# A change to a kernel

A Trainium2 kernel in raw Bass. Each change is traced through the code before it is run; then its result is given, and at the end why.

## The inputs

From the reference program:

~~~python
kernel_name = 'mk_adaln_attn_ffn_d1_seqx_r4_a67d91'
~~~

The reference program's inputs, by name, type and shape:

~~~text
x: float32 [32, 64, 256]
fside_Bx8_0: float32 [32, 8]
condB_sharedgateprob: float32 [32]
itok_B_0_2: int32 [32]
L0_cond_Wg: float32 [8, 256, 1024]
L0_cond_Wu: float32 [8, 256, 1024]
L0_cond_Wd: float32 [8, 1024, 256]
L0_cond_Sg: float32 [256, 1024]
L0_cond_Su: float32 [256, 1024]
L0_cond_Sd: float32 [1024, 256]
L0_attn_W_qkv: float32 [256, 768]
L0_attn_b_qkv: float32 [768]
L0_attn_W_out: float32 [256, 256]
L0_attn_b_out: float32 [256]
L0_attn_w_sur: float32 [256]
L0_attn_b_sur: float32 []
L0_attn_threshold: float32 []
L0_cond2_wi: float32 [5, 256, 1024]
L0_cond2_wo: float32 [5, 1024, 256]
L0_cond2_swi: float32 [2, 256, 1024]
L0_cond2_swo: float32 [2, 1024, 256]
L0_cond2_g1: float32 [768, 256]
L0_cond2_g2: float32 [256, 3]
L0_ffn_ln1_w: float32 [256]
L0_ffn_ln1_b: float32 [256]
L0_ffn_ln2_w: float32 [256]
L0_ffn_ln2_b: float32 [256]
L0_ffn_conv_w: float32 [256, 1, 3]
L0_ffn_attn_w: float32 [256, 768]
L0_ffn_proj_w: float32 [256, 256]
L0_ffn_router_w: float32 [256, 4]
L0_ffn_expert_wv: float32 [4, 256, 2048]
L0_ffn_expert_proj: float32 [4, 1024, 256]
~~~

## The kernel

This version passes the check below. Parts that the changes do not touch are left out, as marked.

~~~python
import math
from contextlib import ExitStack
import numpy as np
import concourse.bass as bass
from concourse import mybir
F32 = mybir.dt.float32
F32R = mybir.dt.float32r
BF16 = mybir.dt.bfloat16
I32 = mybir.dt.int32
ALU = mybir.AluOpType
ACT = mybir.ActivationFunctionType
AX_X = mybir.AxisListType.X
P = 128
B, T, D = 32, 64, 256
N = B * T
KC = D // P
H, DH = 16, 16
F = 1024
FC = F // P
TW = 512
TT = N // TW
BT = TW // T
STEPS = TT * FC
NP = N // P
E_COND, E_TYPE, E_SHARED, E_MOE = 8, 5, 2, 4
SLOT = 256
HEAD = 2
LINE = 512
SLOTS = max((N + E_TYPE * (SLOT - T)) // SLOT, (N + E_MOE * (SLOT - 1)) // SLOT)
# ... lines 30 to 37 stand in the diff
    c[:, C_ID:C_ID + P] = np.eye(P)
    c[:, C_MEAN:C_MEAN + P] = 1.0 / D
    c[:, C_CAUSAL:C_CAUSAL + T] = np.where(np.arange(T)[None] <= (row % T)[:, None], 0.0, NEG)
    c[:, C_HEAD4:C_HEAD4 + H // 4] = (row % T // DH)[:, None] == np.arange(H // 4)[None]
    c[:, C_HALF:C_HALF + 2] = (row // T)[:, None] == np.arange(2)[None]
    inv = (1.0 / np.float32(10000.0) ** (np.arange(0, DH, 2, dtype=np.float32) / np.float32(DH))).astype(np.float32)
# ... lines 44 to 50 stand in the diff
    c[:, C_TWICE:C_TWICE + T] = (row % T)[:, None] == np.arange(T)[None]
    c[:, C_BLOCK:C_BLOCK + NP] = np.arange(NP) - NP
    c[:, C_PLACE] = row
    c[:, C_STEP:C_STEP + HALF_SLOTS + 1] = np.arange(HALF_SLOTS + 1) * (P / SLOT)
    c[:, C_WITHIN:C_WITHIN + P] = np.arange(P) / SLOT
    c[:, C_SPACE:C_SPACE + 2 * H] = np.repeat([-0.5, 0.5], H)
# ... lines 57 to 62 stand in the diff
def aligned(at):
    return (at + 31) // 32 * 32
def fill_line(nc, ctx, side=None):
    short = nc.sbuf_top % LINE if side else -aligned(nc.sbuf_base) % LINE
    if short:
        ctx.enter_context(nc.sbuf_tensor(f"fill_{aligned(nc.sbuf_base)}", [P, short // 4], F32, side=side))
class StageSemaphores:
    def __init__(self, nc, tag):
        self.nc, self.tag, self.held = nc, tag, []
    def __call__(self, name):
        self.held.append(self.nc.alloc_semaphore(name=f"{self.tag}_{name}"))
        return self.held[-1]
# ... lines 75 to 87 left out
class ExpertStage:
    def __init__(self, nc, ctx, tag, ups):
        self.up = ctx.enter_context(nc.sbuf_tensor(f"{tag}_stage_up", [P, ups, KC, F], F32))
# ... lines 91 to 115 left out
def paired_experts(nc, m, x, saved, stage, experts, hyp):
# ... lines 117 to 121 left out
    sem = StageSemaphores(nc, "cond")
# ... lines 123 to 127 left out
        sem(n) for n in ("t_made", "t_chain", "x_rounded", "x_lo_dve", "x_lo_pool", "zeroed"))
# ... lines 129 to 143 left out
    with ExitStack() as s:
        sb = lambda name, shape, dt=F32: s.enter_context(nc.sbuf_tensor(f"cond_{name}", shape, dt))
# ... lines 146 to 171 left out
        def sum_tasks(e, c, first, last, sums):
            if c < 2 and not first:
                sums(e, c + 2)
            elif c > 5 and not last:
                sums(e + 1, c - 6)
# ... lines 177 to 181 left out
        with nc.Block() as block:
            @block.sync
            def _(sp):
                sp.dma_start(m.const[:, 0:P], m.consts_dram[:, 0:P]).then_inc(ident_loaded, 16)
# ... lines 186 to 188 left out
                sp.dma_start(m.const[:, P:], m.consts_dram[:, P:]).then_inc(const_loaded, 16)
# ... lines 190 to 199 left out
                with sp.Fori(1, E - 1) as e:
                    load(e, experts(e))
                load(E - 1, experts(E - 1))
# ... lines 203 to 344 left out
            def _(act):
# ... lines 346 to 359 left out
                def sums(e, j):
# ... lines 361 to 630 left out
            def _(pool):
# ... lines 632 to 649 left out
                def sums(e, j):
# ... lines 651 to 696 left out
                def expert(e, first, last):
                    for c in range(CY):
                        raw_tasks(e, c, first, last, raws)
                        sum_tasks(e, c, first, last, sums)
# ... lines 701 to 787 left out
    sem = StageSemaphores(nc, tag)
# ... lines 789 to 797 left out
        sb = lambda name, shape, dt=F32: s.enter_context(nc.sbuf_tensor(f"{tag}_{name}", shape, dt))
# ... lines 799 to 1017 left out
class AttentionWeights:
    def __init__(self, nc, m, ctx, raw, tag, w_qkv, w_out, b_qkv=None, b_out=None, w_sur=None, side=None):
        sb = lambda name, shape, dt=F32: ctx.enter_context(nc.sbuf_tensor(f"{tag}_{name}", shape, dt, side=side))
# ... lines 1021 to 1026 left out
        if b_qkv is not None:
# ... lines 1028 to 1035 left out
            row = lambda name, n: sb(name, [P, n], F32R)
            self.vb_hi, self.vb_lo, self.vb_both, self.share = row("vb_hi", D), row("vb_lo", D), row("vb_both", D), row("share", P)
# ... lines 1038 to 1047 left out
    def round(self, act):
        act.wait_ge(self.loaded, 16 * len(self.loads))
        if self.biased:
            act.activation(self.share[:], self.m.const[:, C_ONE:C_ONE + 1].to_broadcast([P, P]), ACT.Copy, scale=2.0 / P)
# ... lines 1052 to 1060 left out
            sp.dma_start(dst, src, allow_slow_non_contiguous=True).then_inc(self.loaded, 16)
class Router:
    def __init__(self, nc, ctx, ln_w, ln_b, w_r, x_rows, table, sel):
        sb = lambda name, shape: ctx.enter_context(nc.sbuf_tensor(f"router_{name}", shape, F32))
        self.x_rows, self.table, self.sel = x_rows, table, sel
        self.w, self.b, self.wr = sb("w", [P, D]), sb("b", [P, D]), sb("wr", [P, KC, E_MOE])
        wide = lambda v: v.unsqueeze(0).to_broadcast([P, D])
        self.loads = [(self.w[:], wide(ln_w)), (self.b[:], wide(ln_b)), (self.wr[:], w_r.rearrange("(k p) e -> p k e", p=P))]
        self.loaded = ctx.enter_context(nc.semaphore("router_loaded"))
        fill_line(nc, ctx)
        self.res, self.x = sb("res", [P, 2, KC, P]), sb("x", [P, 2, D])
        self.stats, self.mean, self.rstd = sb("stats", [P, 2, 6]), sb("mean", [P, 2, 2]), sb("rstd", [P, 2])
# ... lines 1073 to 1097 stand in the diff
    return xT[:, c, both].rearrange("p (s t) -> p s t", t=T)[:, :, half]
def hyper_units(nc, m, tag, resT, qk, v_blk, space, spike, wo, bo, load_up, load_down):
    QK, GH, HP, VW, S = 2 * D, H // 4, H // 2, DH + 1, T // 2
    head4 = m.const[:, C_HEAD4:C_HEAD4 + GH]
    keys = (S, T)
    causal = [m.const[:, at:at + n].unsqueeze(1).to_broadcast([P, H, n]) for at, n in zip((C_FIRST, C_SECOND), keys)]
    lag = dict(turn=1, q_blk=1, k_blk=2, score=3, clamp=3, root_sq=3, root_ln=4, root=4, root_add=4, dist_ln=4,
               dist=5, mask=5, top=6, shift=5, prob=6, p_turn=7, p_take=7, mix=8, y=8, y_turn=8, y_take=9, out=9,
               add=9, stretch=1)
    order = dict(tensor='out mix score p_turn y_turn turn',
                 scalar='root_ln dist root p_take prob q_blk root_sq dist_ln',
                 vector='y_take k_blk add top stretch y clamp', gpsimd='mask root_add shift')
    last = max(lag.values())
    sem = StageSemaphores(nc, tag)
    stretched, turned, k_turned, q_taken, k_blocked = (
        sem(n) for n in ("stretched", "turned", "k_turned", "q_taken", "k_blocked"))
    scored, clamped, root_squared, root_logged, rooted = (
        sem(n) for n in ("scored", "clamped", "root_squared", "root_logged", "rooted"))
# ... lines 1116 to 1119 left out
    with ExitStack() as s2:
# ... lines 1121 to 1123 left out
        z, t, u = (sb2(n, [P, 2, H * T]) for n in ("z", "t", "u"))
        prob, pT = sb2("prob", [P, 2, H, T]), sb2("pT", [P, 2, HP, P])
        mx, rec = sb2("mx", [P, 2, H]), sb2("rec", [P, 2, H])
# ... lines 1127 to 1129 left out
        y_ps = m.bank[6][:, 0:H * VW]
        y_ps_h = y_ps.rearrange("p (h v) -> p h v", v=VW)
        yT_ps, o_ps = m.bank[7][:, 0:D], m.bank[7][:, D:2 * D]
        by_head = lambda a, q: a[:, 0:H * keys[q]].rearrange("p (h t) -> p h t", t=keys[q])
        halves = lambda a, q: a.rearrange("p a (h t) -> p a h t", t=keys[q])
        s_ps = [halves(m.ps[:, 2:4, 0:H // 2 * n], q) for q, n in enumerate(keys)]
        wide = lambda a, q: by_head(a[:, q], q)
# ... lines 1137 to 1139 left out
        def run(eng, name, phases):
            for it in range(NP + last):
                for ph in order[name].split():
                    if 0 <= it - lag[ph] < NP:
                        phases[ph](it - lag[ph], (it - lag[ph]) % 2)
        with nc.Block() as block:
# ... lines 1146 to 1151 left out
            def _(pe):
# ... lines 1153 to 1183 left out
                def mix(n, q):
                    pe.wait_ge(p_taken, n + 1)
                    wait(pe, y_scaled, n)
                    for hp in range(HP):
                        for sq in range(4):
                            row = slice(sq * S, (sq + 1) * S)
                            ins = pe.matmul(y_ps[row, hp * 2 * VW:(hp + 1) * 2 * VW], pT[:, q, hp, row],
# ... lines 1191 to 1221 left out
            def _(act):
                copy = lambda dst, src: act.activation(dst, src, ACT.Copy)
                def root_square(n, q):
                    act.wait_ge(clamped, n + 1)
                    wait(act, masked, n - 1)
                    act.activation(wide(t, q), wide(z, q), ACT.Square).then_inc(root_squared, 1)
                def root_log(n, q):
                    act.wait_ge(root_squared, n + 1)
                    act.activation(wide(t, q), wide(t, q), ACT.Ln, bias=m.minus_one[:]).then_inc(root_logged, 1)
                def root(n, q):
                    act.wait_ge(root_logged, n + 1)
                    act.activation(wide(t, q), wide(t, q), ACT.Exp, scale=0.5).then_inc(rooted, 1)
                def dist_log(n, q):
                    act.wait_ge(root_added, n + 1)
                    act.activation(wide(t, q), wide(z, q), ACT.Ln).then_inc(dist_logged, 1)
                def dist(n, q):
                    act.wait_ge(dist_logged, n + 1)
                    act.activation(wide(t, q), wide(t, q), ACT.Square, scale=0.5).then_inc(dist_done, 1)
                def exponential(n, q):
# ... lines 1241 to 1244 left out
                    act.activation(prob[:, q, :, 0:keys[q]], wide(u, q), ACT.Exp).then_inc(prob_done, 1)
# ... lines 1246 to 1253 left out
            def _(dve):
                def stretch(i, q):
                    wait(dve, turned, i - 1)
                    dve.tensor_tensor(x[:, q].rearrange("p (h d) -> p h d", d=DH), qk[:, i].rearrange("p (h d) -> p h d", d=DH),
                                      space[:, i].unsqueeze(2).to_broadcast([P, 2 * H, DH]), ALU.mult).then_inc(stretched, 1)
# ... lines 1259 to 1265 left out
                def clamp(n, q):
                    dve.wait_ge(scored, n + 1)
                    wait(dve, dist_logged, n - 1)
                    dve.tensor_scalar(halves(z[:, q, 0:H * keys[q]].rearrange("p (a n) -> p a n", a=2), q), s_ps[q], float(np.float32(1.0 + 1e-7)), None, ALU.max).then_inc(clamped, 1)
                def top(n, q):
                    dve.wait_ge(masked, n + 1)
                    wait(dve, shifted, n - 1)
                    dve.tensor_reduce(mx[:, q], wide(u, q), AX_X, ALU.max).then_inc(max_done, 1)
                def scale_y(n, q):
                    dve.wait_ge(mixed, n + 1)
                    wait(dve, y_scaled, n - 1)
                    dve.reciprocal(rec[:, q], y_ps_h[:, :, DH]).then_inc(rec_steps, 1)
                    dve.wait_ge(rec_steps, n + 1)
                    wait(dve, y_turned, n - 1)
                    dve.scalar_tensor_tensor(y[:, q].rearrange("p (h d) -> p h d", d=DH), y_ps_h[:, :, 0:DH], spike[:, n:n + 1],
                                             rec[:, q].unsqueeze(2).to_broadcast([P, H, DH]), ALU.mult, ALU.mult).then_inc(y_scaled, 1)
# ... lines 1282 to 1294 left out
            def _(pool):
                def root_add(n, q):
                    pool.wait_ge(rooted, n + 1)
                    pool.tensor_tensor(wide(z, q), wide(z, q), wide(t, q), ALU.add).then_inc(root_added, 1)
                def mask(n, q):
                    pool.wait_ge(dist_done, n + 1)
                    wait(pool, prob_done, n - 1)
                    pool.tensor_tensor(wide(u, q), causal[q], wide(t, q), ALU.subtract).then_inc(masked, 1)
                def shift(n, q):
                    pool.wait_ge(max_done, n + 1)
                    pool.tensor_tensor(wide(u, q), wide(u, q), mx[:, q].unsqueeze(2).to_broadcast([P, H, keys[q]]),
# ... lines 1306 to 1309 left out
def hyper_attention(nc, m, tag, srcT, resT, w, load_up, load_down):
    QK = 2 * D
    HP = H // 2
    VW = DH + 1
    SUB = TW // P
    half2 = m.const[:, C_HALF:C_HALF + 2]
    with ExitStack() as s:
        sb = lambda name, shape, dt=F32: s.enter_context(nc.sbuf_tensor(f"{tag}_{name}", shape, dt))
# ... lines 1318 to 1323 left out
        space = sb("space", [P, NP, 2 * H])
        sem = StageSemaphores(nc, tag + "_in")
# ... lines 1326 to 1332 left out
        with ExitStack() as s1:
# ... lines 1334 to 1340 left out
            r2, ln, root, inv, ep, en, sm, ser, below, cosh = (
                sb1(n, [P, NP, 2 * H]) for n in ("r2", "ln", "root", "inv", "ep", "en", "sm", "ser", "below", "cosh"))
            LINKS = 15
            qk_ps, v_ps = [m.bank[0], m.bank[1]], [m.bank[2][:, 0:D], m.bank[3][:, 0:D]]
            heads = lambda x: x.rearrange("p (h d) -> p h d", d=DH)
            with nc.Block() as block:
# ... lines 1347 to 1362 left out
                def _(pe):
                    pe.wait_ge(w.loaded, 16 * len(w.loads))
                    pe.wait_ge(w.ready, 1)
                    for i in range(NP):
# ... lines 1367 to 1369 left out
                        for ps, done, taken, cols in ((qk_ps, qk_done, qk_taken, slice(0, QK)),
# ... lines 1371 to 1374 left out
                            more = cols.start == QK
                            for k in range(KC):
                                for x, wx in ((src_hi, wq_hi), (src_hi, wq_lo), (src_lo, wq_hi)):
                                    ins = pe.matmul(ps[i % 2], x[:, q, k, t], wx[:, k, cols], start=(n == 0),
                                                    stop=(n == 3 * KC - 1 and not more))
                                    n += 1
                            if more:
# ... lines 1382 to 1385 left out
                    for i in range(NP):
                        for sq in range(4):
                            row, token = sq * T // 2, (i // 2 * 4 + sq) * T + i % 2 * T // 2
                            for k in range(KC):
                                ins = pe.matmul(m.bank[7][row:row + T // 2, i:i + 1], srcT[:, k, token:token + T // 2], ws[:, k:k + 1],
# ... lines 1391 to 1393 left out
                def _(act):
# ... lines 1395 to 1398 left out
                    def block_values(tt, h):
                        if h == 0:
                            act.wait_ge(v_doubled[tt % 2], 64 * (tt // 2 + (2 if tt == TT - 1 else 1)))
                        vo = v_blk[:, tt * SUB:(tt + 1) * SUB].rearrange("p i j g h v -> p (i j g) h v")[:, :, h, 0:DH]
                        vi = v_two[:, tt % 2].rearrange("p i j (g h d) -> p (i j g) h d", h=2, d=DH)[:, :, h]
# ... lines 1404 to 1420 left out
                    for rows, half in ((slice(0, P // 2), w.vb_hi), (slice(P // 2, P), w.vb_lo)):
                        act.activation(w.vb_both[rows], half[rows], ACT.Copy).then_inc(bias_joined, 1)
# ... lines 1423 to 1447 left out
                def _(dve):
# ... lines 1449 to 1463 left out
                    def space_norm(i):
                        dve.wait_ge(squared, i + 1)
                        x = heads(sq[:, i % 2])
                        dve.tensor_reduce(r2[:, i], x[:, :, 1:], AX_X, ALU.add).then_inc(made, 1)
                    def link(ins):
                        links[0] += 1
                        ins.then_inc(norm, 1)
                        dve.wait_ge(norm, links[0])
# ... lines 1472 to 1488 left out
                    def choose(at):
                        link(dve.scalar_tensor_tensor(ser[:, at], r2[:, at], 1.0, ser[:, at], ALU.is_lt, ALU.mult))
                        link(dve.tensor_tensor(ser[:, at], ser[:, at], sm[:, at], ALU.add))
                        link(dve.tensor_tensor(cosh[:, at], ep[:, at], en[:, at], ALU.add))
# ... lines 1493 to 1534 left out
def rotary(nc, m, srcT, src_at, resT, w, router, stored):
    tag = "rope"
    QK, GH = 2 * D, H // 4
# ... lines 1538 to 1546 left out
    order = dict(tensor="h_turn y_turn p_turn turn out mix route score",
# ... lines 1548 to 1552 left out
    sem = StageSemaphores(nc, tag)
# ... lines 1554 to 1565 left out
        sem(n) for n in ("x2_taken", "scaled", "weighed", "totalled", "lifted", "h_turned", "h_taken", "routed", "kept"))
    chosen, last_steps, last_lifted = sem("chosen"), sem("last_steps"), sem("last_lifted")
    with ExitStack() as s:
        sb = lambda name, shape, dt=F32: s.enter_context(nc.sbuf_tensor(f"{tag}_{name}", shape, dt))
# ... lines 1570 to 1587 left out
        heads = lambda a: a.rearrange("p (h d) -> p h d", d=DH)
# ... lines 1589 to 1592 left out
        y_ps = m.bank[6][:, 0:H * VW]
        y_ps_h = y_ps.rearrange("p (h v) -> p h v", v=VW)
        yT_ps, o_ps = m.bank[7][:, 0:D], m.bank[7][:, D:2 * D]
        hT_ps, lg_ps = m.bank[0][:, D:2 * D], m.bank[1][:, D:D + E_MOE]
        LATE = NP - (lag["keep"] - lag["aggr"]) - 1
        late_ps = m.bank[1][:, D + E_MOE:D + E_MOE * (NP - LATE + 1)]
# ... lines 1599 to 1607 left out
        def run(eng, name, phases, between=None):
            mine = order[name].split()
            def step(it, half, par):
                for ph in mine:
                    if not isinstance(it, int) or 0 <= it - lag[ph] < NP:
                        phases[ph](it - lag[ph], (par + lag[ph]) % 2, half + (par - lag[ph]) // 2)
# ... lines 1614 to 1618 left out
            with eng.Fori(first // 2, NP // 2) as half:
                for par in range(2):
                    step(half * 2 + par, half, par)
            for it in range(NP, NP + last):
                step(it, it // 2, it % 2)
        with nc.Block() as block:
            @block.sync
            def _(sp):
# ... lines 1627 to 1649 left out
                def bring_sum(i, q, nth):
                    wait(sp, out_done, i - 1)
                    sp.dma_start(router.res[:, q], resT[:, :, bass.ds(i * P, P)]).then_inc(sum_brought[q], 16)
                def bring_x(i, q, nth):
                    wait(sp, totalled, i - 1)
                    sp.dma_start(router.x[:, q], router.x_rows[bass.ds(i * P, P)]).then_inc(x_brought[q], 16)
                def store(i, q, nth):
                    sp.wait_ge(totalled, i + 1)
                    lifted_rows(sp, i)
                    sp.dma_start(router.table[bass.ds(i * P, P)], router.rows[:, q]).then_inc(stored[q], 16)
                router.load(sp)
# ... lines 1661 to 1672 left out
            def _(pe):
# ... lines 1674 to 1740 left out
                def out(i, q, nth):
# ... lines 1742 to 1746 left out
                    for c in range(KC):
                        ins = pe.matmul(o_ps[:, c * P:(c + 1) * P], router.res[:, q, c], m.ident, start=False, stop=(c == KC - 1))
                    ins.then_inc(out_done, 1)
                def h_turn(i, q, nth):
# ... lines 1751 to 1754 left out
                    for c in range(KC):
                        ins = pe.transpose(hT_ps[:, c * P:(c + 1) * P], router.rows[:, q, c * P:(c + 1) * P], m.ident)
                    ins.then_inc(h_turned, 1)
                def route(i, q, nth):
                    pe.wait_ge(h_taken, i + 1)
                    wait(pe, kept, LATE if late(i) else i)
                    lg = late_ps[:, (i - LATE) * E_MOE:(i - LATE + 1) * E_MOE] if late(i) else lg_ps
                    behind = i + lag["route"] - lag["turn"] + 1
                    wait(pe, k_blocked, behind if not isinstance(i, int) else min(behind, NP))
                    for c in range(KC):
                        if not isinstance(i, int) and c == KC - 1:
                            score_ready(i + lag["route"] - lag["score"])
                        ins = pe.matmul(lg, router.hT[:, q, c], router.wr[:, c], start=(c == 0), stop=(c == KC - 1))
# ... lines 1768 to 1780 left out
                pe.wait_ge(router.loaded, 16 * len(router.loads))
                run(pe, "tensor", dict(turn=turn, score=score, p_turn=p_turn, mix=mix, y_turn=y_turn, out=out, h_turn=h_turn, route=route))
            @block.scalar
            def _(act):
# ... lines 1785 to 1788 left out
                def block_values(tt, h):
                    if h == 0:
                        act.wait_ge(v_doubled[tt % 2], 64 * (tt // 2 + (2 if tt == TT - 1 else 1)))
                    vo = v_blk[:, tt * SUB:(tt + 1) * SUB].rearrange("p i j g h v -> p (i j g) h v")[:, :, h, 0:DH]
                    vi = v_two[:, tt % 2].rearrange("p i j (g h d) -> p (i j g) h d", h=2, d=DH)[:, :, h]
# ... lines 1794 to 1822 left out
                def take_x2(i, q, nth):
                    act.wait_ge(out_done, i + 1)
                    wait(act, scaled, i - 1)
                    act.activation(router.x2[:, q], o_ps, ACT.Copy).then_inc(x2_taken, 1)
                def inverse(i, q, nth):
                    act.wait_ge(averaged, i + 1)
                    wait(act, lifted, i - 1)
                    act.activation(router.rstd[:, q:q + 1], router.mean[:, q, 1:2], ACT.Ln, bias=router.eps[:]).then_inc(logged, 1)
                    act.wait_ge(logged, i + 1)
                    act.activation(router.rstd[:, q:q + 1], router.rstd[:, q:q + 1], ACT.Exp, scale=-0.5).then_inc(rstd_done, 1)
                def h_take(i, q, nth):
                    act.wait_ge(h_turned, i + 1)
                    wait(act, routed, i - 1)
                    act.activation(router.hT[:, q].rearrange("p c n -> p (c n)"), hT_ps, ACT.Copy).then_inc(h_taken, 1)
# ... lines 1837 to 1869 left out
            def _(dve):
# ... lines 1871 to 1876 left out
                def times_cos(i):
                    dve.wait_ge(qk_done, i + 1)
                    dve.wait_ge(copied, i + 1)
                    dve.tensor_tensor(heads(qk[:, i]), heads(qk_ps[i % 2]),
                                      m.const[:, C_COS:C_COS + DH].unsqueeze(1).to_broadcast([P, 2 * H, DH]),
# ... lines 1882 to 1893 left out
                def clamp(i, q, nth):
                    dve.wait_ge(scored, i + 1)
                    wait(dve, prob_done, i - 1)
                    dve.scalar_tensor_tensor(u[:, q], s_ps, DH ** -0.5, causal, ALU.mult, ALU.add).then_inc(masked, 1)
                def top(i, q, nth):
# ... lines 1899 to 1905 left out
                    dve.tensor_reduce(mx[:, q], u[:, q], AX_X, ALU.max).then_inc(max_done, 1)
                def scale_y(i, q, nth):
                    dve.wait_ge(mixed, i + 1)
                    wait(dve, y_scaled, i - 1)
                    dve.reciprocal(rec[:, q], y_ps_h[:, :, DH]).then_inc(rec_steps, 1)
                    dve.wait_ge(rec_steps, i + 1)
                    wait(dve, y_turned, i - 1)
                    dve.tensor_tensor(heads(y[:, q]), y_ps_h[:, :, 0:DH], rec[:, q].unsqueeze(2).to_broadcast([P, H, DH]),
                                      ALU.mult).then_inc(y_scaled, 1)
                def statistics(i, q, nth):
                    dve.wait_ge(x2_taken, i + 1)
                    dve.bn_stats(router.stats[:, q], router.x2[:, q]).then_inc(gathered, 1)
                def aggregate(i, q, nth):
# ... lines 1919 to 1922 left out
                    dve.bn_aggr(router.mean[:, q], router.stats[:, q]).then_inc(averaged, 1)
                def finish(i, q, nth):
# ... lines 1925 to 1929 left out
                    xn = router.xn[:, q]
                    dve.tensor_scalar(xn, router.x2[:, q], router.mean[:, q, 0:1], router.rstd[:, q:q + 1],
                                      ALU.subtract, ALU.mult).then_inc(last_steps, 1)
                    dve.wait_ge(last_steps, 1)
                    dve.tensor_tensor(xn, xn, router.w[:], ALU.mult).then_inc(last_steps, 1)
# ... lines 1935 to 1937 left out
                    dve.tensor_tensor(router.rows[:, q, 0:D], xn, router.b[:], ALU.add).then_inc(last_lifted, 1)
                def keep(i, q, nth):
# ... lines 1940 to 1942 left out
                    dve.tensor_copy(router.logits[:, bass.ds(i, 1)].rearrange("p o e -> p (o e)"), lg_ps).then_inc(kept, 1)
# ... lines 1944 to 1951 left out
                    elif i == 7:
                        split_src(3)
                    elif i == 10:
                        block_k(0, 0, 0)
                    elif i == 12:
                        clamp(0, 0, 0)
                        top(0, 0, 0)
                    elif i == 13:
                        block_k(1, 1, 0)
                run(dve, "vector", dict(k_blk=block_k, clamp=clamp, top=top, y=scale_y, stats=statistics, aggr=aggregate, finish=finish, keep=keep),
                    lambda it: rotate(NP - 1) if it == EARLY else None)
# ... lines 1963 to 1969 stand in the diff
                    pool.wait_ge(copied, i + 1)
                    if i >= 2:
                        pool.wait_ge(made, i - 1)
                    e = DH // 2
                    sin = m.const[:, C_SIN:C_SIN + DH].unsqueeze(1)
                    a, r = heads(x32[:, i % 2]), heads(rot[:, i % 2])
                    pool.tensor_tensor(r[:, :, 0:e], a[:, :, e:], sin[:, :, 0:e].to_broadcast([P, 2 * H, e]), ALU.mult)
                    pool.tensor_tensor(r[:, :, e:], a[:, :, 0:e], sin[:, :, e:].to_broadcast([P, 2 * H, e]),
                                       ALU.mult).then_inc(turned_sin, 1)
                def shift(i, q, nth):
                    pool.wait_ge(max_done, i + 1)
                    pool.tensor_tensor(u[:, q], u[:, q], mx[:, q].unsqueeze(2).to_broadcast([P, H, T]),
                                       ALU.subtract).then_inc(shifted, 1)
                def total(i, q, nth):
# ... lines 1984 to 1989 left out
                    pool.tensor_tensor(router.rows[:, q, D:], router.x2[:, q], router.x[:, q], ALU.add).then_inc(totalled, 1)
                def by_vector(i):
                    return isinstance(i, int) and i == NP - 1
                def normalize(i, q, nth):
                    if by_vector(i):
                        return
                    pool.tensor_scalar(router.xn[:, q], router.x2[:, q], router.mean[:, q, 0:1], router.rstd[:, q:q + 1],
                                       ALU.subtract, ALU.mult).then_inc(scaled, 1)
                def weigh(i, q, nth):
# ... lines 1999 to 2001 left out
                    pool.tensor_tensor(router.xn[:, q], router.xn[:, q], router.w[:], ALU.mult).then_inc(weighed, 1)
                def lift(i, q, nth):
# ... lines 2004 to 2007 left out
                    pool.tensor_tensor(router.rows[:, q, 0:D], router.xn[:, q], router.b[:], ALU.add).then_inc(lifted, 1)
                pool.memset(router.eps[:], LN_EPS).then_inc(eps_set, 1)
                column = v_blk[:].rearrange("p i j g h v -> p (i j g) h v")[:, :, :, DH]
# ... lines 2011 to 2015 left out
                pool.wait_ge(router.loaded, 16 * len(router.loads))
# ... lines 2017 to 2020 left out
        sb = lambda name, shape: ctx.enter_context(nc.sbuf_tensor(f"join_{name}", shape, F32, side="right"))
# ... lines 2022 to 2030 left out
def join(nc, m, eo_rows, sent, sumT, s0, s1, gate, rope):
    sem = StageSemaphores(nc, "join")
# ... lines 2033 to 2044 left out
    with ExitStack() as s:
        sb = lambda name, shape: s.enter_context(nc.sbuf_tensor(f"join_{name}", shape, F32))
        y, first = sb("y", [P, NP, D]), sb("first", [B, D])
        first_T, heavy = sb("first_T", [P, KC, B]), sb("heavy", [P, KC, 3, B])
        lg, top, tot, w = sb("lg", [P, 3, B]), sb("top", [P, B]), sb("tot", [P, B]), sb("gates", [P, 3, B])
# ... lines 2050 to 2053 left out
        mean = m.const[:, C_MEAN:C_MEAN + P]
# ... lines 2055 to 2065 left out
        with nc.Block() as block:
# ... lines 2067 to 2126 left out
            def _(act):
# ... lines 2128 to 2132 left out
                act.activation(lg[:], lg[:], ACT.Exp, scale=float(D)).then_inc(e_done, 1)
# ... lines 2134 to 2167 left out
            def _(dve):
                def link(n, ins):
                    ins.then_inc(chain, 1)
                    dve.wait_ge(chain, n)
# ... lines 2172 to 2180 left out
                each = lambda x: x[:].unsqueeze(1).to_broadcast([P, 3, B])
                link(1, dve.tensor_reduce(top[:], per.rearrange("p j b -> p b j"), AX_X, ALU.max))
                link(2, dve.tensor_tensor(lg[:], per, each(top), ALU.subtract))
                dve.wait_ge(e_done, 1)
                link(3, dve.tensor_reduce(tot[:], lg[:].rearrange("p j b -> p b j"), AX_X, ALU.add))
                link(4, dve.reciprocal(tot[:], tot[:]))
                dve.tensor_tensor(w[:], lg[:], each(tot), ALU.mult).then_inc(gates_set, 1)
# ... lines 2188 to 2220 left out
                                dve.wait_ge(conv_s[c], t + 1)
                        ins.then_inc(conv_done[c], 1)
                mix(0)
                mix(1)
                steps((0, centre), (2, convolve), (0, lambda t: mix(t + 2) if t + 2 < TT else None), (1, normalize))
    sem.give_back()
class Lists:
    def __init__(self, nc, m, sem, sb, sel, experts, banks, room, known_first):
        self.known_first = known_first
        self.m, self.sel, self.experts = m, sel, experts
        self.counted, self.ranked, self.chain = sem("counted"), sem("ranked"), sem("chain")
# ... lines 2232 to 2247 stand in the diff
        self.links, self.upto = 0, None
        self.rank_ps, self.count_ps = (bank.rearrange("p (i e) -> p i e", e=experts) for bank in self.banks)
        self.found_ps = banks[0][:, 256:256 + 2 * HALF_SLOTS]
    def rank(self, pe):
        m, chosen = self.m, self.sel[:].rearrange("p i e -> p (i e)")
        pe.matmul(self.banks[1], m.const[:, C_EACH:C_EACH + P], chosen, start=True, stop=True).then_inc(self.counted, 1)
        pe.matmul(self.banks[0], m.const[:, C_BEFORE:C_BEFORE + P], chosen, start=True, stop=True).then_inc(self.ranked, 1)
    def linked(self, dve, ins):
        self.links += 1
# ... lines 2257 to 2310 stand in the diff
        dve.tensor_tensor(self.token_hot[:, :, 0], self.half_hot[:],
                          m.const[:, C_BLOCK:C_BLOCK + NP].unsqueeze(2).to_broadcast([P, NP, HALF_SLOTS]), ALU.mult)
        dve.tensor_scalar(self.token_hot[:, :, 1], self.half_hot[:], m.const[:, C_PLACE:C_PLACE + 1], None, ALU.mult)
    def hot_rows(self, dve, k):
        part, i = [P, NP // 4, P], slice(k * NP // 4, (k + 1) * NP // 4)
        dve.tensor_tensor(self.row_hot[:, i], self.row_of[:, i].unsqueeze(2).to_broadcast(part),
                          self.m.const[:, C_WITHIN:C_WITHIN + P].unsqueeze(1).to_broadcast(part), ALU.is_equal).then_inc(self.hot_made, 1)
    def find(self, pe):
        for i in range(NP):
            if i % (NP // 4) == 0:
                pe.wait_ge(self.hot_made, i // (NP // 4) + 1)
# ... lines 2322 to 2324 left out
    def take(self, dve):
        dve.wait_ge(self.found, 1)
        dve.tensor_scalar(self.number[:], self.found_ps[:, 0:HALF_SLOTS], float(P), float(N), ALU.mult, ALU.add).then_inc(self.inverted, 1)
        dve.wait_ge(self.inverted, 5)
        dve.tensor_tensor(self.number[:], self.number[:], self.found_ps[:, HALF_SLOTS:], ALU.add).then_inc(self.inverted, 1)
        dve.wait_ge(self.inverted, 6)
        dve.tensor_scalar(self.m.slot_source[:], self.number[:], float(N - 1), None, ALU.min).then_inc(self.listed, 1)
        dve.tensor_scalar(self.m.slot_token[:], self.number[:], 0.0, None, ALU.add)
class SlotStage:
    def __init__(self, nc, ctx, m, tag, ups, experts, up, down, table, target, sent, stored):
        sb = lambda name, shape: ctx.enter_context(nc.sbuf_tensor(f"{tag}_{name}", shape, F32))
        pair = lambda name: [ctx.enter_context(nc.semaphore(f"{tag}_{name}{i}")) for i in range(2)]
        self.m, self.experts, self.up_source, self.down_source = m, experts, up, down
        self.ups, self.table, self.target, self.width = ups, table, target, table.shape[1]
        self.fence = sb("gather_fence", [P, HALF_SLOTS])
        fill_line(nc, ctx)
        self.up, self.down = sb("stage_up", [P, 2, ups, KC, F]), sb("stage_dn", [P, 2, FC, D])
        self.x_row = sb("x_row", [P, 2, SLOT // P, self.width])
# ... lines 2343 to 2345 left out
    def expert(self, sp, s):
        return sp.value_load(self.m.slot_expert[0:1, bass.ds(s, 1)], min_val=0, max_val=self.experts - 1)
    def gather(self, pool, s, q):
        one = self.m.const[:, C_ONE:C_ONE + 1]
        for i in range(SLOT // P):
            k = s * (SLOT // P) + i
# ... lines 2352 to 2362 left out
def wait_sent(eng, sent):
    for q in range(2):
        eng.wait_ge(sent[q], 16 * (SLOT // P) * ((SLOTS + 1 - q) // 2))
# ... lines 2366 to 2379 left out
class LoadLate(Prelude):
# ... lines 2381 to 2383 left out
    def sync_late(self, sp):
        sp.wait_ge(self.slots.x_loaded[(SLOTS - 1) % 2], 16 * (SLOT // P) * ((SLOTS + 1) // 2))
# ... lines 2386 to 2424 left out
def routed_ffn(nc, m, tag, swiglu, stage, prelude):
    ups = 2 if swiglu else 1
    n = SLOTS
    HALVES, LAG, UB, HB = SLOT // P, 3, 4, 4
    DN = LAG + 1
    sem = StageSemaphores(nc, tag)
# ... lines 2431 to 2440 left out
    with ExitStack() as s_:
        sb = lambda name, shape, dt=F32: s_.enter_context(nc.sbuf_tensor(f"{tag}_{name}", shape, dt))
# ... lines 2443 to 2445 left out
        x_hi, x_lo = sb("x_hi", [P, 2, KC, SLOT], F32R), sb("x_lo", [P, 2, KC, SLOT], F32R)
        h_hi, h_lo = sb("h_hi", [P, HB, SLOT], F32R), sb("h_lo", [P, HB, SLOT], F32R)
# ... lines 2448 to 2452 left out
        if swiglu:
            silu = sb("silu", [P, 2, SLOT])
        up_ps = [[m.bank[i][:, j * SLOT:(j + 1) * SLOT] for j in range(ups)] for i in range(UB)]
# ... lines 2456 to 2459 left out
        def run(eng, slot):
            slot(0, 0, 0)
            full = (n - 3) // 2
            with eng.Fori(0, full) as pairs:
                slot(pairs * 2 + 1, pairs, 1)
                slot(pairs * 2 + 2, pairs + 1, 0)
            for s in range(2 * full + 1, n):
# ... lines 2467 to 2469 left out
        with nc.Block() as block:
            @block.sync
            def _(sp):
# ... lines 2473 to 2480 left out
                full = (n - 3) // 2
                with sp.Fori(0, full) as pairs:
                    for u in range(2):
                        load(pairs * 2 + 3 + u, (3 + u) % 2)
                for s in range(3 + 2 * full, n):
# ... lines 2486 to 2488 left out
            def _(pool):
# ... lines 2490 to 2493 left out
                def send(s, q, i):
                    pool.wait_ge(y_taken, s + 1 + (i if is_last(s) else 0))
                    pool.tensor_tensor(fence[:, q, i], m.const[:, C_ONE:C_ONE + 1], m.const[:, C_ONE:C_ONE + 1], ALU.mult)
# ... lines 2497 to 2644 left out
            def _(dve):
# ... lines 2646 to 2650 left out
                def round_dn(s, nth, q, f):
                    if f % 2 == 1:
                        if f == 1:
                            dve.wait_ge(dn_loaded[q], 16 * (nth + 1))
                        one = m.const[:, C_ONE:C_ONE + 1].to_broadcast([P, D])
# ... lines 2656 to 2716 left out
def program(nc, a, out):
    with ExitStack() as ctx:
        m = Memory()
        sb = lambda name, shape, dt=F32: ctx.enter_context(nc.sbuf_tensor(name, shape, dt))
# ... lines 2721 to 2728 left out
        m.const = sb("const", [P, C_END])
# ... lines 2730 to 2738 left out
        m.typed_rows = scratch("typed_rows", N, D)
# ... lines 2740 to 2765 left out
        with ExitStack() as both:
# ... lines 2767 to 2772 left out
            with ExitStack() as s:
                wg, wu, wd = a["L0_cond_Wg"], a["L0_cond_Wu"], a["L0_cond_Wd"]
                sg, su, sd = one(a["L0_cond_Sg"]), one(a["L0_cond_Su"]), one(a["L0_cond_Sd"])
                def experts(e):
# ... lines 2777 to 2786 left out
        with ExitStack() as s, ExitStack() as right:
# ... lines 2788 to 2816 left out
            router = Router(nc, s, a["L0_ffn_ln2_w"], a["L0_ffn_ln2_b"], a["L0_ffn_router_w"], typed_table, moe_table, m.moe_sel)
            rotary(nc, m, s0, s0_at, m.sumT, rope, router, moe_stored)
        with ExitStack() as s:
            wv = a["L0_ffn_expert_wv"]
            halves = lambda e: tuple(up(wv)(e)[:, :, j * F:(j + 1) * F] for j in range(2))
# ... lines 2822 to 2851 left out
~~~

## The check

Each version is built for the chip and then run in the instruction-level simulator with its race detector on. The run must end, and the outputs must be finite and agree with the reference within bounds. A version can fail by a data race, a semaphore race, a deadlock, NaN or inf, wrong values, a read of memory that it has not written, or a refusal by the build. The simulator fills memory that was never written with NaN and refuses most reads of bytes that still belong to an earlier tile.

## Change 1, to the kernel above

~~~diff
--- before.py
+++ after.py
@@ -30,8 +30,8 @@
 LN_EPS = 1e-5
 NEG = -1.0e30
 HALF_SLOTS = SLOTS * SLOT // P
-C_ID, C_MEAN, C_CAUSAL, C_HEAD4, C_HALF, C_COS, C_SIN, C_BEFORE, C_EACH, C_IOTA, C_ONE, C_TWICE, C_BLOCK, C_PLACE, C_STEP, C_WITHIN, C_SPACE, C_FIRST, C_SECOND, C_END = np.cumsum(
-    [0, P, P, T, H // 4, 2, DH, DH, P, P, SLOTS, 2, T, NP, 1, HALF_SLOTS + 1, P, 2 * H, T // 2, T]).tolist()
+C_ID, C_MEAN, C_CAUSAL, C_HEAD4, C_HALF, C_COS, C_SIN, C_BEFORE, C_EACH, C_IOTA, C_ONE, C_TWICE, C_BLOCK, C_PLACE, C_STEP, C_WITHIN, C_SPACE, C_FIRST, C_SECOND, C_ORDER, C_END = np.cumsum(
+    [0, P, P, T, H // 4, 2, DH, DH, P, P, SLOTS, 2, T, NP, 1, HALF_SLOTS + 1, P, 2 * H, T // 2, T, E_MOE]).tolist()
 def shape_constants():
     c = np.zeros((P, C_END), np.float32)
     row = np.arange(P)
@@ -44,7 +44,7 @@
     ang = ((row % T).astype(np.float32)[:, None] * inv[None]).astype(np.float32)
     c[:, C_COS:C_COS + DH] = np.concatenate([np.cos(ang), np.cos(ang)], 1)
     c[:, C_SIN:C_SIN + DH] = np.concatenate([-np.sin(ang), np.sin(ang)], 1)
-    c[:, C_BEFORE:C_BEFORE + P] = (row[:, None] < row[None]) / SLOT
+    c[:, C_BEFORE:C_BEFORE + P] = ((row[:, None] < row[None]) - 1.0) / SLOT
     c[:, C_EACH:C_EACH + P] = 1.0 / SLOT
     c[:, C_ONE:C_ONE + 2] = 1.0
     c[:, C_IOTA:C_IOTA + SLOTS] = np.arange(SLOTS)
@@ -57,6 +57,7 @@
     query = row % (T // 2)
     c[:, C_FIRST:C_FIRST + T // 2] = np.where(np.arange(T // 2)[None] <= query[:, None], 0.0, NEG)
     c[:, C_SECOND:C_SECOND + T] = np.where(np.arange(T)[None] <= query[:, None] + T // 2, 0.0, NEG)
+    c[:, C_ORDER:C_ORDER + E_MOE] = E_MOE - np.arange(E_MOE)
     return c
 class Memory:
     pass
@@ -1073,25 +1074,25 @@
         fill_line(nc, ctx)
         self.x2, self.xn, self.rows, self.hT = sb("x2", [P, 2, D]), sb("xn", [P, 2, D]), sb("rows", [P, 2, 2 * D]), sb("hT", [P, 2, KC, P])
         self.eps, self.logits = sb("eps", [P, 1]), sb("logits", [P, NP, E_MOE])
-        self.best, self.free, self.hot = sb("best", [P, NP]), sb("free", [P, NP]), sb("hot", [P, NP, E_MOE])
+        self.best, self.hot = sb("best", [P, NP]), sb("hot", [P, NP, E_MOE])
     def load(self, sp):
         for dst, src in self.loads:
             sp.dma_start(dst, src, allow_slow_non_contiguous=True).then_inc(self.loaded, 16)
-    def choose(self, dve, sem):
+    def choose(self, dve, sem, m_const):
         step = [0]
         def link(ins):
             step[0] += 1
             ins.then_inc(sem, 1)
             dve.wait_ge(sem, step[0])
-        lg, hot, free, sel = self.logits, self.hot, self.free, self.sel
-        link(dve.tensor_reduce(self.best[:], lg[:], AX_X, ALU.max))
-        link(dve.tensor_tensor(hot[:], lg[:], self.best[:].unsqueeze(2).to_broadcast([P, NP, E_MOE]), ALU.is_equal))
-        link(dve.tensor_scalar(free[:], hot[:, :, 0], -1.0, 1.0, ALU.mult, ALU.add))
-        link(dve.tensor_copy(sel[:, :, 0], hot[:, :, 0]))
-        for e in range(1, E_MOE):
-            link(dve.tensor_tensor(sel[:, :, e], hot[:, :, e], free[:], ALU.mult))
-            if e < E_MOE - 1:
-                link(dve.tensor_tensor(free[:], free[:], sel[:, :, e], ALU.subtract))
+        lg, hot, best, sel = self.logits, self.hot, self.best, self.sel
+        wide = [P, NP, E_MOE]
+        order = m_const[:, C_ORDER:C_ORDER + E_MOE].unsqueeze(1).to_broadcast(wide)
+        each = lambda x: x[:].unsqueeze(2).to_broadcast(wide)
+        link(dve.tensor_reduce(best[:], lg[:], AX_X, ALU.max))
+        link(dve.tensor_tensor(hot[:], lg[:], each(best), ALU.is_equal))
+        link(dve.tensor_tensor(hot[:], hot[:], order, ALU.mult))
+        link(dve.tensor_reduce(best[:], hot[:], AX_X, ALU.max))
+        link(dve.tensor_tensor(sel[:], order, each(best), ALU.is_equal))
 def unit_tokens(xT, c, n):
     both = slice(n // 2 * 2 * P, (n // 2 + 1) * 2 * P)
     half = slice(n % 2 * T // 2, (n % 2 + 1) * T // 2)
@@ -1963,7 +1964,7 @@
                 dve.wait_ge(routed, NP)
                 dve.tensor_copy(router.logits[:, LATE:].rearrange("p i e -> p (i e)"), late_ps).then_inc(kept, 1)
                 dve.wait_ge(kept, LATE + 1)
-                router.choose(dve, chosen)
+                router.choose(dve, chosen, m.const)
             @block.gpsimd
             def _(pool):
                 def times_sin(i):
@@ -2232,16 +2233,17 @@
         self.owned, self.hot_made, self.found, self.listed = sem("owned"), sem("hot_made"), sem("found"), sem("listed")
         self.inverted = sem("inverted")
         self.full = N // SLOT
-        self.sums = [sb(f"sums{k}", [P, NP, experts]) for k in range(2)]
-        self.more, self.used = sb("more", [P, experts, self.full]), sb("used", [P, experts])
-        self.end, self.start = sb("end", [P, experts]), sb("start", [P, experts])
+        self.pad, self.short = NP // 2, 4
+        self.sums = [sb(f"sums{k}", [P, self.pad + NP, experts]) for k in range(2)]
+        self.more = sb("more", [P, experts, self.full])
+        self.ends = [sb(f"ends{k}", [P, self.short + experts]) for k in range(2)]
         self.place, self.at = sb("place", [P, NP, experts]), sb("at", [P, NP])
         self.past, self.owner = sb("past", [P, SLOTS, experts]), sb("owner", [P, SLOTS])
-        self.halves, self.row_of = sb("halves", [P, NP]), sb("row_of", [P, NP])
-        ends = np.cumsum([0, NP * P // 2, NP * (HALF_SLOTS + 1), NP * HALF_SLOTS]).tolist()
+        self.half, self.row_of = sb("half", [P, NP]), sb("row_of", [P, NP])
+        ends = np.cumsum([0, NP * P // 2, NP * HALF_SLOTS]).tolist()
         piece = [room[:, i:j] for i, j in zip(ends, ends[1:])]
         self.row_hot = piece[0].bitcast(BF16).rearrange("p (i r) -> p i r", i=NP)
-        self.past_half, self.half_hot = (x.rearrange("p (i s) -> p i s", i=NP) for x in piece[1:])
+        self.half_hot = piece[1].rearrange("p (i s) -> p i s", i=NP)
         self.token_hot = sb("token_hot", [P, NP, 2, HALF_SLOTS], BF16)
         self.number = sb("number", [P, HALF_SLOTS])
         self.banks = [bank[:, 0:NP * experts] for bank in banks]
@@ -2257,54 +2259,58 @@
         ins.then_inc(self.chain, 1)
         dve.wait_ge(self.chain, self.links)
     def count_up(self, dve):
+        pad = self.pad
+        x, y = self.sums
+        for empty in (x[:, 0:pad], y[:, 0:pad], self.ends[0][:, 0:self.short], self.ends[1][:, 0:self.short]):
+            self.linked(dve, dve.memset(empty, 0.0))
         dve.wait_ge(self.counted, 1)
-        x, y = self.sums
-        self.linked(dve, dve.tensor_copy(x[:], self.count_ps))
+        self.linked(dve, dve.tensor_copy(x[:, pad:], self.count_ps))
         k = 1
         while k < NP:
-            dve.tensor_copy(y[:, 0:k], x[:, 0:k])
-            self.linked(dve, dve.tensor_tensor(y[:, k:], x[:, k:], x[:, 0:NP - k], ALU.add))
+            self.linked(dve, dve.tensor_tensor(y[:, pad:], x[:, pad:], x[:, pad - k:pad + NP - k], ALU.add))
             x, y = y, x
             k *= 2
-        self.upto = x
+        self.upto = x[:, pad:]
     def bound(self, dve):
-        experts, full, end, x = self.experts, self.full, self.end, self.upto
+        experts, full, x, short = self.experts, self.full, self.upto, self.short
+        a, b = self.ends
+        used = a[:, short:]
         iota = self.m.const[:, C_IOTA:C_IOTA + SLOTS]
         self.linked(dve, dve.tensor_tensor(self.more[:], x[:, NP - 1].unsqueeze(2).to_broadcast([P, experts, full]),
                                            iota[:, 0:full].unsqueeze(1).to_broadcast([P, experts, full]), ALU.is_gt))
-        self.linked(dve, dve.tensor_reduce(self.used[:], self.more[:], AX_X, ALU.add))
+        self.linked(dve, dve.tensor_reduce(used, self.more[:], AX_X, ALU.add))
         if self.known_first:
-            self.linked(dve, dve.tensor_scalar(self.used[:, 0:1], self.used[:, 0:1], 1.0, None, ALU.max))
-        self.linked(dve, dve.tensor_copy(end[:], self.used[:]))
-        for e in range(1, experts):
-            self.linked(dve, dve.tensor_tensor(end[:, e:e + 1], end[:, e:e + 1], end[:, e - 1:e], ALU.add))
-        self.linked(dve, dve.tensor_tensor(self.start[:], end[:], self.used[:], ALU.subtract))
+            self.linked(dve, dve.tensor_scalar(a[:, short:short + 1], a[:, short:short + 1], 1.0, None, ALU.max))
+        k = 1
+        while k < experts:
+            self.linked(dve, dve.tensor_tensor(b[:, short:], a[:, short:], a[:, short - k:short + experts - k], ALU.add))
+            a, b = b, a
+            k *= 2
+        self.end, self.start = a[:, short:], a[:, short - 1:short + experts - 1]
     def put(self, dve):
         x, place, wide = self.upto, self.place, [P, NP, self.experts]
         dve.wait_ge(self.ranked, 1)
-        self.linked(dve, dve.tensor_tensor(place[:], x[:], self.count_ps, ALU.subtract))
-        self.linked(dve, dve.tensor_tensor(place[:], place[:], self.rank_ps, ALU.add))
-        self.linked(dve, dve.tensor_tensor(place[:], place[:], self.start[:].unsqueeze(1).to_broadcast(wide), ALU.add))
+        self.linked(dve, dve.tensor_tensor(place[:], x, self.rank_ps, ALU.add))
+        self.linked(dve, dve.tensor_tensor(place[:], place[:], self.start.unsqueeze(1).to_broadcast(wide), ALU.add))
         self.linked(dve, dve.tensor_tensor(place[:], place[:], self.sel[:], ALU.mult))
         self.linked(dve, dve.tensor_reduce(self.at[:], place[:], AX_X, ALU.add))
     def own(self, dve):
         m, experts = self.m, self.experts
         wide = [P, SLOTS, experts]
         self.linked(dve, dve.tensor_tensor(self.past[:], m.const[:, C_IOTA:C_IOTA + SLOTS].unsqueeze(2).to_broadcast(wide),
-                                           self.end[:].unsqueeze(1).to_broadcast(wide), ALU.is_ge))
+                                           self.end.unsqueeze(1).to_broadcast(wide), ALU.is_ge))
         self.linked(dve, dve.tensor_reduce(self.owner[:], self.past[:], AX_X, ALU.add))
         dve.tensor_scalar(m.slot_expert[:], self.owner[:], float(experts - 1), None, ALU.min).then_inc(self.owned, 1)
     def row_numbers(self, dve):
-        wide = [P, NP, HALF_SLOTS + 1]
-        dve.tensor_tensor(self.past_half[:], self.at[:].unsqueeze(2).to_broadcast(wide),
-                          self.m.const[:, C_STEP:C_STEP + HALF_SLOTS + 1].unsqueeze(1).to_broadcast(wide),
-                          ALU.is_ge).then_inc(self.inverted, 1)
+        wide, whole = [P, NP, HALF_SLOTS], 2.0 ** 23 * P / SLOT
+        dve.tensor_scalar(self.half[:], self.at[:], 0.5 / SLOT - P / SLOT / 2, whole, ALU.add, ALU.add).then_inc(self.inverted, 1)
         dve.wait_ge(self.inverted, 1)
-        dve.tensor_tensor(self.half_hot[:], self.past_half[:, :, 0:HALF_SLOTS], self.past_half[:, :, 1:],
-                          ALU.subtract).then_inc(self.inverted, 1)
-        dve.tensor_reduce(self.halves[:], self.past_half[:, :, 1:], AX_X, ALU.add).then_inc(self.inverted, 1)
-        dve.wait_ge(self.inverted, 3)
-        dve.scalar_tensor_tensor(self.row_of[:], self.halves[:], -P / SLOT, self.at[:], ALU.mult, ALU.add).then_inc(self.inverted, 1)
+        dve.tensor_scalar(self.half[:], self.half[:], -whole, None, ALU.add).then_inc(self.inverted, 1)
+        dve.wait_ge(self.inverted, 2)
+        dve.tensor_tensor(self.row_of[:], self.at[:], self.half[:], ALU.subtract).then_inc(self.inverted, 1)
+        dve.tensor_tensor(self.half_hot[:], self.half[:].unsqueeze(2).to_broadcast(wide),
+                          self.m.const[:, C_STEP:C_STEP + HALF_SLOTS].unsqueeze(1).to_broadcast(wide),
+                          ALU.is_equal).then_inc(self.inverted, 1)
         dve.wait_ge(self.inverted, 4)
     def hot_tokens(self, dve):
         m = self.m
~~~

### Trace

1. Hunks in order.
- Constants: adds `C_ORDER` (4 columns, values 4, 3, 2, 1). `C_BEFORE` becomes `((row < col) - 1)/SLOT`.
- `Router`: `free` is dropped. `choose` uses `best`, `hot`, `sel` and `C_ORDER`, and its call passes `m.const`.
- `Lists.__init__`: `sums` become [P, 8+16, experts]. `used`, `end` and `start` are replaced by the padded pair `ends` [P, 4+experts]. `past_half` is gone, `halves` becomes `half`, and `room` is recut.
- `count_up`, `bound`, `put`, `own`: padded scans, `self.end` and `self.start` as slices, two subtractions fewer.
- `row_numbers`: the compare against steps is replaced by rounding with a large constant. Semaphore `inverted` is used.

2. Constants. N=2048, NP=16, P=128, SLOT=256. Slot counts are 3008//256 = 11 and 3068//256 = 11, so SLOTS=11 and HALF_SLOTS=22. The `cumsum` list grows by one entry and the names by one. `C_SECOND` is followed by `T` columns and then by `C_ORDER`. The loads `m.const[:, P:]` and `[P, C_END]` take in the new columns.

3. Does `choose` pick the first maximal expert? `hot` is 0/1, then is multiplied by 4, 3, 2, 1. The max is 4-e for the lowest tied e, and `order == best` gives a one-hot there. Five linked operations with increments 1 to 5 are each waited. `best` is overwritten at link 4, after its reader `is_equal` was waited on at link 2. Both inputs of each operation are SBUF, all on partitions from 0. This closes by the `dve.wait_ge(sem, step[0])` inside `link`.

4. Rank. `rank` multiplies by `C_BEFORE` as stationary, so out[col] = (rank - count)/256 for each block. `place = x + rank_ps` then equals inclusive sum - count + rank, as before. The values are multiples of 1/256 of small size, exact in fp32. One operand is PSUM and one SBUF, so the single PSUM input rule is kept. The scan still reads `count_ps` after `wait_ge(self.counted, 1)`, and `put` keeps `wait_ge(self.ranked, 1)`.

5. Is the padded scan complete? k = 1, 2, 4, 8 with pad 8: the read starts at column 7, 6, 4, 0 and covers 16 columns. Both pads are zeroed by linked memsets and never written afterwards. `x[:, pad:]` is fully written by the copy, and `y[:, pad:]` by each step before the swap. The result equals the inclusive prefix. No overlap exists inside an instruction, since x and y are distinct tensors.

6. Does `bound` hold for 5 experts? k = 1, 2, 4 with short 4: the read starts at 3, 2, 0 and has width 5. Three swaps leave `a = ends[1]`, whose pad is zero. For 4 experts k = 1, 2, leaving `ends[0]`. `start` is `a[:, 3:3+experts]` = 0, end0, end1, ..., which equals end - used, the forced first slot included. `own` reads `self.end` as a plain slice, matching the dropped `[:]`.

7. `room`: `row_hot` keeps columns 0:1024, and `half_hot` takes 1024:1376 (16*22 = 352). The old layout ended at 1024+368+352 = 1744, so the need shrinks. `sums` grow by 8*5*4 = 160 bytes each, partly repaid by removed tiles.

8. Semaphore `inverted` in `row_numbers`: increments 1 and 2 are waited individually. `row_of` and `half_hot` give 3 and 4, then `wait_ge(self.inverted, 4)`. `take` still begins with its own increment to 5. Each wait needs every increment issued so far, so no ambiguous wait arises.

9. Arithmetic of `row_numbers`. The old code gave floor(2*at) through `is_ge` counts. The new constant is 0.5/256 - 0.25 = -127/512, and `whole = 2**23 * 0.5 = 2**22`. For at = 0.5k + r/256 with r in 0..127, the offset sum is 0.5k + (2r - 127)/512, always within 127/512 of 0.5k. With spacing 0.5 this rounds to 0.5k without ties. Middle trip: at = 3.5 + 100/256 gives 3.5 + 73/512, and 2^22 + 3.643 rounds to 2^22 + 3.5. Correct. Last: half slot 21, r=127 gives 10.5 + 127/512, rounding to 10.5. Correct.

10. Is the spacing 0.5 for every sum? fp32 spacing is 0.5 only from 2^22 upward. Just below 2^22 it is 0.25. For k=0 and r < 64 the offset sum is negative, so the total lies below 2^22. At r=0 it is 2^22 - 127/512 = 2^22 - 0.248, whose nearest fp32 is 2^22 - 0.25. After `-whole`, `half` is -0.25 rather than 0. The same holds while (2r - 127)/512 < -0.125, that is r = 0..31. For r = 32..63 the total rounds to 2^22, so those are right.
The Vector engine computes in fp32, and even an unrounded intermediate is rounded on the write to the F32 tile `half`.

11. Does any token have at = 0..31/256? `start` of the first expert is 0 and the strict rank begins at 0, so the first tokens of expert 0 take places 0, 1, 2, .... With an empty expert 0 and no forced slot, the next expert starts at 0. With 2048 tokens over four or five experts, up to 32 such tokens are lost per list.

12. Consequence. `half_hot` compares -0.25 with `C_STEP` values 0, 0.5, ..., so the row is all zero and both parts of `token_hot` are zero. Places 0..31 of slot 0 find nothing: `number` = 0*128 + 2048 = N. `slot_source` becomes N-1 and `slot_token` becomes N, the code for an empty place. The real tokens appear in no place, so their rows in the target table, such as `typed_rows` (`scratch("typed_rows", N, D)`), are not scattered.

13. What a reader of those rows meets: the scatter and later read lines are left out. A scratch row nobody wrote holds NaN in the simulator. Later stages read such rows. Had another stage prefilled them, the result would be finite and wrong.

14. Weighing. The scans, rank, choice and semaphores close. The rounding at `whole` fails deterministically for the first 32 places. The result is missing rows on every schedule, most likely seen as NaN from unwritten scratch rows. Finite wrong values are the alternative.

Verdict before the run: it produces NaN or inf (chance of passing: 4 in 100).

### Result

The version produced NaN or inf.

~~~text
NonfiniteError: typed_rows has 256 nan elements, 3.125%
~~~

## Trying a fix

Steps 9 to 13 found it: `whole` at 2**22 admits quarter spacing below it. The 256 NaN are one row of D; at 3.125% the read covers 32 rows, likely each sequence's first token. A repair can keep every sum within the 0.5 spacing.

~~~diff
--- before.py
+++ after.py
@@ -2303,5 +2303,5 @@
         dve.tensor_scalar(m.slot_expert[:], self.owner[:], float(experts - 1), None, ALU.min).then_inc(self.owned, 1)
     def row_numbers(self, dve):
-        wide, whole = [P, NP, HALF_SLOTS], 2.0 ** 23 * P / SLOT
+        wide, whole = [P, NP, HALF_SLOTS], 3.0 * 2.0 ** 22 * P / SLOT
         dve.tensor_scalar(self.half[:], self.at[:], 0.5 / SLOT - P / SLOT / 2, whole, ALU.add, ALU.add).then_inc(self.inverted, 1)
         dve.wait_ge(self.inverted, 1)
~~~

The constant becomes 6291456, midway between 2**22 and 2**23, so sums from about -0.25 to 10.75 past it all have spacing 0.5. The offset stays under a quarter, so no tie arises; subtracting the multiple of 0.5 is exact. No count, wait or space changes. The remaining risk is a second fault in the later routed lists, which the early NaN would have hidden; the printed lines show none. Chance of passing: 93 in 100.

The patched version passed the check.

The run confirms that raising `whole` to 6291456 cures the fault, with `choose`, the padded scans, `C_BEFORE` and the rounding kept; the patched version was not run on a chip. Nothing is given up, and no order is added. The hunks were run only together, so none of them is proven alone. The reading of 32 rows as each sequence's first token guesses at a left-out read and stays unproven.

## Why change 1 failed

The deciding rule is fp32 spacing: it halves just below a power of two, so a rounding constant at the power can round a negative offset sum to half a step. The Trainium skill (VectorE: DVE Perf Modes) states that the Vector engine computes in fp32, and `half` is an `F32` tile. Before the change, `is_ge` counts against `C_STEP` involved no rounding, and place 0 passed the step 0. By the same fp32 arithmetic a chip would lose the same tokens; what it would read in their rows is not shown (not run).

The trace in hindsight. The verdict was right. Step 10 decided it: "`half` is -0.25 rather than 0", for r = 0..31, since (2r - 127)/512 < -0.125 needs 2r < 63. Step 9's "Correct" is stated for spacing 0.5, and its cases hold.

Step 13 rested on left-out scatter and read lines and left prefilled rows open. The result settles the second point: `typed_rows` held NaN, so no stage had left finite values in that row. That the row belongs to a lost token is inferred, since the scatter and the read are left out. The patched version keeps the new `choose`, the padded scans and `C_BEFORE`, and it passed, which agrees with the closings in steps 3 to 8. Step 7's "partly repaid by removed tiles" does not hold within `Lists`: at 5 experts the pair `ends` takes 72 bytes per partition where `used`, `end` and `start` took 60.

To carry over. When a change rounds by adding and subtracting a large power of two, test the smallest input whose offset sum is negative: just below that power the fp32 spacing halves, so where such a sum rounds to half a step, as to -0.25 here, one cure is a constant inside the binade, as 1.5 times the power is. Where no offset sum is negative, the power itself serves, as long as every sum stays below the next power.
